# A change to a kernel

A Trainium2 kernel in raw Bass. Each change is traced through the code before it is run; then its result is given, and at the end why.

## The reference

~~~python
import numpy as np
import jax
import jax.numpy as jnp
def _softmax(x, axis=-1):
    return jax.nn.softmax(x, axis=axis)
def _gelu(x):
    return jax.nn.gelu(x, approximate=True)
def _silu(x):
    return jax.nn.silu(x)
def _sigmoid(x):
    return jax.nn.sigmoid(x)
def _layernorm(x, axis=-1, eps=1e-05):
    m = jnp.mean(x, axis=axis, keepdims=True)
    v = jnp.var(x, axis=axis, keepdims=True)
    return (x - m) / jnp.sqrt(v + eps)
def _scatter_add(tgt, idx, src, axis=0):
    return tgt.at[idx].add(src)
def _segment_sum(src, seg, n):
    return jax.ops.segment_sum(src, seg, n)
kernel_name = 'mk_rec_standalone_d1_rec_r8_b4fa67'
def setup_inputs(seed: int=0):
    np.random.seed(seed)
    _w = jnp.asarray
    def _rec_inputs():
        import jax
        import jax.numpy as jnp
        _rk = jax.random.key(seed)
        r_x = -9.29491e-05 + 1.00016 * jax.random.normal(jax.random.fold_in(_rk, 1), (2048, 39, 64), jnp.float32)
        return r_x
    r_x = _rec_inputs()
    def _L0_rec_setup():
        import jax, jax.numpy as jnp
        import numpy as np
        key = jax.random.key(seed)
        ks = jax.random.split(key, 4)
        B, F, D, A = (256, 39, 64, 64)
        x = jax.random.normal(ks[0], (B, F, D), dtype=jnp.float32)
        W_w = jax.random.normal(ks[1], (D, A), dtype=jnp.float32) * (1.0 / np.sqrt(D))
        b_w = jnp.zeros((A,), dtype=jnp.float32)
        W_h = jax.random.normal(ks[2], (A,), dtype=jnp.float32) * (1.0 / np.sqrt(A))
        b_h = jnp.zeros((1,), dtype=jnp.float32)
        W_p = jax.random.normal(ks[3], (D, 1), dtype=jnp.float32) * (1.0 / np.sqrt(D))
        b_p = jnp.zeros((1,), dtype=jnp.float32)
        return {'x': x, 'W_w': W_w, 'b_w': b_w, 'W_h': W_h, 'b_h': b_h, 'W_p': W_p, 'b_p': b_p}
    _L0_rec_all = _L0_rec_setup()
    _L0_rec_in = {k: v for k, v in _L0_rec_all.items() if k in ('W_w', 'b_w', 'W_h', 'b_h', 'W_p', 'b_p')}
    del _L0_rec_all
    return {'r_x': r_x, 'L0_rec_W_w': _L0_rec_in['W_w'], 'L0_rec_b_w': _L0_rec_in['b_w'], 'L0_rec_W_h': _L0_rec_in['W_h'], 'L0_rec_b_h': _L0_rec_in['b_h'], 'L0_rec_W_p': _L0_rec_in['W_p'], 'L0_rec_b_p': _L0_rec_in['b_p']}
def reference(r_x, L0_rec_W_w, L0_rec_b_w, L0_rec_W_h, L0_rec_b_h, L0_rec_W_p, L0_rec_b_p):
    import jax
    import jax.numpy as jnp
    def _L0_rec_ref(x, W_w, b_w, W_h, b_h, W_p, b_p):
        import jax, jax.numpy as jnp
        import numpy as np
        B, F, D = x.shape
        row, col = np.triu_indices(F, k=1)
        ip = x[:, row, :] * x[:, col, :]
        hidden = jax.nn.relu(jnp.einsum('bpd,da->bpa', ip, W_w) + b_w)
        logits = jnp.einsum('bpa,a->bp', hidden, W_h) + b_h[0]
        a = jax.nn.softmax(logits, axis=1)[:, :, None]
        pooled = jnp.sum(a * ip, axis=1)
        return pooled @ W_p + b_p
    y = _L0_rec_ref(r_x, L0_rec_W_w, L0_rec_b_w, L0_rec_W_h, L0_rec_b_h, L0_rec_W_p, L0_rec_b_p)
    return y
_drawn_inputs = setup_inputs
def setup_inputs(seed=0):
    import zlib
    import numpy as np
    out = dict(_drawn_inputs(seed))
    spreads = {'L0_rec_b_w': (0.0, 0.1)}
    factors = {}
    for name, (base, spread) in spreads.items():
        noise = np.random.default_rng([zlib.crc32(name.encode()), seed]).standard_normal(out[name].shape)
        drawn = base * np.exp(spread * noise) if base else spread * noise
        out[name] = jnp.asarray(drawn.astype(out[name].dtype))
    for name, factor in factors.items():
        out[name] = (out[name] * factor).astype(out[name].dtype)
    return out
~~~

## The kernel

This version passes the check below. Lines that stand in the diff are not repeated here, as marked.

~~~python
import concourse.bass as bass
from concourse import mybir
from contextlib import ExitStack
def bass_pairwise_attention_pooling(
    nc: bass.Bass,
    x: bass.AP,
    w_hidden: bass.AP,
    b_hidden: bass.AP,
    w_logit: bass.AP,
    b_logit: bass.AP,
    w_out: bass.AP,
    b_out: bass.AP,
# ... lines 13 to 19 stand in the diff
    BATCHES, FIELDS, D = x.shape
    A = w_hidden.shape[1]
    P = 2 * D
    assert P == 128 and A == D and FIELDS % 2 == 1
    HALF = BATCHES // 2
    OFFSETS = FIELDS // 2
# ... lines 26 to 51 stand in the diff
            return ctx.enter_context(nc.sbuf_tensor(name, shape, dt))
        def ps(name, shape):
            return ctx.enter_context(nc.psum_tensor(name, shape, fp32))
        def sem(name):
# ... lines 56 to 95 stand in the diff
        exps_ready = sem("exps_ready")
        pooled_ready = sem("pooled_ready")
# ... lines 98 to 104 stand in the diff
            def load(unit, slot):
# ... lines 106 to 132 stand in the diff
                    at = 32 * q + 16 * h
                    sp.dma_start(y_dram[q, h, :, :], y_all[at:at + GROUP_STEPS, :],
                                 allow_slow_non_contiguous=True).then_inc(y_stored, 16)
            sp.wait_ge(y_stored, 16 * 2 * QUADS)
        @block.gpsimd
        def _(pool):
            nc.gpsimd.memset(ident[:, :], 0.0).then_inc(ident_ready, 1)
            pool.wait_ge(ident_ready, 1)
            nc.gpsimd.affine_select(out=ident[:, :], in_=ident[:, :], compare_op=ALU.not_equal, fill=1.0,
# ... lines 142 to 283 stand in the diff
                        last = nc.tensor.matmul(z[col:col + A, q % 2, b, 0:cols.stop - cols.start],
                                                w_tiles[row:row + D, col:col + A],
# ... lines 286 to 359 stand in the diff
    import numpy as _np
    import concourse.bacc as _bacc
    from concourse import mybir as _mybir
    from concourse.bass_utils import run_bass_kernel_spmd as _run
    nc = _bacc.Bacc("TRN2", target_bir_lowering=False, num_devices=1)
    arrays, args = {}, []
    for name in _INS:
        a = _np.ascontiguousarray(inputs[name])
        arrays[f"in_{name}_dram"] = a
        args.append(nc.dram_tensor(f"in_{name}_dram", a.shape, _mybir.dt.from_np(a.dtype), kind="ExternalInput").ap())
    for i, (shape, dtype) in enumerate(_OUTS):
        dt = _mybir.dt.from_np(_np.dtype(dtype))
        args.append(nc.dram_tensor(f"out_{i}_dram", shape, dt, kind="ExternalOutput").ap())
    bass_pairwise_attention_pooling(nc, *args)
    r = _run(nc, [arrays], core_ids=[0])
    return r.results[0]["out_0_dram"]
~~~

## The check

Each version is built for the chip and then run in the instruction-level simulator with its race detector on. The run must end, and the outputs must be finite and agree with the reference within bounds. A version can fail by a data race, a semaphore race, a deadlock, NaN or inf, wrong values, a read of memory that it has not written, or a refusal by the build. The simulator fills memory that was never written with NaN and refuses most reads of bytes that still belong to an earlier tile.

## Change 1, to the kernel above

~~~diff
--- before.py
+++ after.py
@@ -13,7 +13,6 @@
     y: bass.AP,
 ):
     fp32 = mybir.dt.float32
-    bf16 = mybir.dt.bfloat16
     ALU = mybir.AluOpType
     ACT = mybir.ActivationFunctionType
     AX = mybir.AxisListType
@@ -26,26 +25,30 @@
     PAIRS = FIELDS * OFFSETS
     WIDE = FIELDS + OFFSETS
     QUADS = 4
-    BODY = 4
+    STEPS = HALF // QUADS
     GROUP_STEPS = P // 2 // QUADS
-    GROUP_BODIES = GROUP_STEPS // BODY
-    GROUPS = HALF // (GROUP_STEPS * QUADS)
-    BODIES = GROUPS * GROUP_BODIES
+    GROUPS = STEPS // GROUP_STEPS
+    GROUP_UNITS = GROUP_STEPS // 2
+    UNITS = STEPS // 2
     UNIT_DUOS = 2 * QUADS
-    UNITS = HALF // UNIT_DUOS
     CHUNKS = UNIT_DUOS // 2
     ROWS = 2 * FIELDS
-    HALF_DUOS = UNIT_DUOS // 2
+    AHEAD = 4
+    SLOTS = 4
+    assert GROUP_UNITS % SLOTS == 0 and GROUP_STEPS % AHEAD == 0
     BANK = 512
     HCOLS = (PAIRS + 1) // 2
     PARTS = (slice(0, HCOLS), slice(HCOLS, PAIRS))
-    ZCOLS = HCOLS + HCOLS % 2
     LOWEST = -3.0e38
-    LOGIT, VALUE, KINDS = (0, 1), 2, 3
-    XCOLS = slice(ZCOLS, ZCOLS + ROWS)
-    assert ZCOLS + ROWS <= BANK
+    XCOLS = slice(0, 2 * ROWS)
+    GCOLS = slice(2 * ROWS, 2 * ROWS + UNIT_DUOS // 2 * WIDE)
+    GROWS = D + FIELDS
+    assert GCOLS.stop <= BANK
     x_rows_dram = x.rearrange("(h c r) f d -> h (r f) c d", h=2, r=2)
     y_dram = y.rearrange("(h g t q) o -> q h t (g o)", h=2, g=GROUPS, q=QUADS)
+    gram = nc.dram_tensor("gram", [BATCHES, FIELDS, WIDE], fp32, kind="Internal").ap()
+    gram_units = gram.rearrange("(h n p j) i w -> h j i n p w", h=2, n=UNITS, j=2)
+    gram_rows = gram.rearrange("(h t q) i w -> h q t (i w)", h=2, q=QUADS)
     ctx = ExitStack()
     with ctx:
         def sb(name, shape, dt=fp32):
@@ -56,40 +59,46 @@
             return ctx.enter_context(nc.semaphore(name))
         w_tiles = sb("w_tiles", [P, P])
         b_col = sb("b_col", [P, 1])
-        head_cols = sb("head_cols", [P, KINDS, 32 + GROUP_STEPS - 1])
-        head_w = sb("head_w", [P, KINDS, BODY, 32])
+        wh_col = sb("wh_col", [P, 1])
+        wp_col = sb("wp_col", [P, 1])
         bh_col = sb("bh_col", [P, 1])
         bp_col = sb("bp_col", [P, 1])
+        head_w = sb("head_w", [P, GROUP_STEPS, 2, 32])
         ident = sb("ident", [ROWS, ROWS])
-        ones_row = sb("ones_row", [1, P], bf16)
-        zero_row = sb("zero_row", [1, HCOLS], bf16)
-        last_row = sb("last_row", [1, HCOLS], bf16)
-        x_rows = sb("x_rows", [ROWS, 2, CHUNKS, 2 * D])
-        x_wide = sb("x_wide", [P, 2, UNIT_DUOS, WIDE])
-        prod = sb("prod", [P, BODY, QUADS, PAIRS])
+        x_rows = sb("x_rows", [ROWS, SLOTS, CHUNKS, 2 * D])
+        x_wide = sb("x_wide", [P, SLOTS, UNIT_DUOS, WIDE])
+        x_scaled = sb("x_scaled", [P, 2, UNIT_DUOS, FIELDS])
+        prod = sb("prod", [P, AHEAD, QUADS, PAIRS])
         hidden = sb("hidden", [P, 2, QUADS, 2, HCOLS])
+        gram_out = sb("gram_out", [P, 2, 2, CHUNKS, WIDE])
+        values = sb("values", [P, 2, 2 * HCOLS])
         neg_max = sb("neg_max", [P, 1])
         exp_bias = sb("exp_bias", [P, 1])
         exps = sb("exps", [P, 2, HCOLS])
-        weighted = sb("weighted", [P, 2, HCOLS])
+        weighted = sb("weighted", [P, 2 * HCOLS])
         exp_sum = sb("exp_sum", [P, 1])
         pooled = sb("pooled", [P, 1])
         inv_sum = sb("inv_sum", [P, 1])
         y_all = sb("y_all", [P, GROUPS])
         z = ps("z", [P, 2, 2, BANK])
-        heads = ps("heads", [P, 2, 2, BANK])
+        logits = ps("logits", [P, 2, BANK])
+        cross = ps("cross", [P, 2, BANK])
         zeroed = sem("zeroed")
         params = sem("params")
+        head_w_ready = sem("head_w_ready")
         ident_ready = sem("ident_ready")
-        x_loaded = [sem("x_loaded0"), sem("x_loaded1")]
+        x_loaded = [sem(f"x_loaded{i}") for i in range(SLOTS)]
         x_transposed = sem("x_transposed")
         x_spread = sem("x_spread")
+        x_scaled_ready = sem("x_scaled_ready")
+        gram_ready = sem("gram_ready")
+        gram_copied = sem("gram_copied")
+        gram_written = [sem(f"gram_written{i}") for i in range(2)]
+        values_loaded = [sem(f"values_loaded{i}") for i in range(2)]
         prod_ready = sem("prod_ready")
         z_claimed = sem("z_claimed")
         z_ready = sem("z_ready")
         hidden_ready = sem("hidden_ready")
-        head_w_ready = sem("head_w_ready")
-        values_done = sem("values_done")
         logits_done = sem("logits_done")
         max_ready = sem("max_ready")
         bias_ready = sem("bias_ready")
@@ -98,7 +107,9 @@
         inv_ready = sem("inv_ready")
         y_ready = sem("y_ready")
         y_stored = sem("y_stored")
-        N_PARAMS = 14
+        N_PARAMS = 12
+        GRAM_DMAS = 4
+        VALUE_DMAS = 2 * QUADS
         block = ctx.enter_context(nc.Block())
         @block.sync
         def _(sp):
@@ -106,27 +117,54 @@
                 for h in range(2):
                     sp.dma_start(x_rows[:, slot, :, h * D:(h + 1) * D],
                                  x_rows_dram[h, :, bass.ds(unit * CHUNKS, CHUNKS), :]).then_inc(x_loaded[slot], 16)
-            load(0, 0)
-            load(1, 1)
-            sp.wait_ge(zeroed, 1)
-            for h in range(2):
-                rows = slice(h * D, (h + 1) * D)
-                for c in range(2):
-                    sp.dma_start(w_tiles[rows, c * A:(c + 1) * A], w_hidden).then_inc(params, 16)
-                sp.dma_start(b_col[rows, :], b_hidden.rearrange("(a o) -> a o", o=1)).then_inc(params, 16)
-                for b, kind in enumerate(LOGIT):
-                    at = GROUP_STEPS - 1 + GROUP_STEPS * (h ^ b)
-                    sp.dma_start(head_cols[rows, kind, at:at + 1],
-                                 w_logit.rearrange("(a o) -> a o", o=1)).then_inc(params, 16)
-                at = GROUP_STEPS - 1 + GROUP_STEPS * h
-                sp.dma_start(head_cols[rows, VALUE, at:at + 1], w_out).then_inc(params, 16)
-            for col, scalar in ((bh_col, b_logit), (bp_col, b_out)):
-                sp.dma_start(col[:, :],
-                             scalar.rearrange("(a o) -> a o", o=1).broadcast_to((P, 1))).then_inc(params, 16)
-            with sp.Fori(1, UNITS // 2) as u:
-                for slot in range(2):
-                    sp.wait_ge(x_transposed, 2 * u + slot - 1)
-                    load(2 * u + slot, slot)
+            def write_gram(unit, slot):
+                sp.wait_ge(gram_copied, unit + 1)
+                for j in range(2):
+                    for h in range(2):
+                        at = (h ^ j) * D
+                        sp.dma_start(gram_units[h, j, :, bass.ds(unit, 1), :, :],
+                                     gram_out[at:at + FIELDS, slot, j, :, :]).then_inc(gram_written[slot], 16)
+            def load_values(g, slot):
+                for written in gram_written:
+                    sp.wait_ge(written, 16 * GRAM_DMAS * (GROUP_UNITS // 2) * (g + 1))
+                for q in range(QUADS):
+                    for h in range(2):
+                        at = 32 * q + GROUP_STEPS * h
+                        first = gram_rows[h, q, bass.ds(GROUP_STEPS * g, GROUP_STEPS), 1:2]
+                        bands = bass.AP(first.tensor, first.offset,
+                                        [first.ap[0], [WIDE + 1, FIELDS], [1, OFFSETS]])
+                        sp.dma_start(values[at:at + GROUP_STEPS, slot, 0:PAIRS].rearrange(
+                            "p (i k) -> p i k", k=OFFSETS), bands).then_inc(values_loaded[slot], 16)
+            for unit in range(SLOTS):
+                load(unit, unit)
+                if unit == 0:
+                    for h in range(2):
+                        rows = slice(h * D, (h + 1) * D)
+                        for c in range(2):
+                            sp.dma_start(w_tiles[rows, c * A:(c + 1) * A], w_hidden).then_inc(params, 16)
+                        for col, vector in ((b_col, b_hidden.rearrange("(a o) -> a o", o=1)),
+                                            (wh_col, w_logit.rearrange("(a o) -> a o", o=1)), (wp_col, w_out)):
+                            sp.dma_start(col[rows, :], vector).then_inc(params, 16)
+                    for col, scalar in ((bh_col, b_logit), (bp_col, b_out)):
+                        sp.dma_start(col[:, :],
+                                     scalar.rearrange("(a o) -> a o", o=1).broadcast_to((P, 1))).then_inc(params, 16)
+            def group(g, pairs, last=False):
+                for m in range(GROUP_UNITS):
+                    unit = GROUP_UNITS * g + m
+                    if not (last and m >= GROUP_UNITS - SLOTS):
+                        sp.wait_ge(x_transposed, unit + 1)
+                        load(unit + SLOTS, m % SLOTS)
+                    if m == GROUP_UNITS - 1 and not (isinstance(g, int) and g < 2):
+                        sp.wait_ge(pooled_ready, g - 1)
+                    write_gram(unit, m % 2)
+                load_values(g, pairs)
+            group(0, 0)
+            group(1, 1)
+            with sp.Fori(1, GROUPS // 2 - 1) as k:
+                group(2 * k, 0)
+                group(2 * k + 1, 1)
+            group(GROUPS - 2, 0)
+            group(GROUPS - 1, 1, last=True)
             sp.wait_ge(y_ready, GROUPS)
             for q in range(QUADS):
                 for h in range(2):
@@ -142,142 +180,164 @@
                                     base=0, pattern=[[-1, ROWS]], channel_multiplier=1).then_inc(ident_ready, 1)
         @block.vector
         def _(dve):
-            nc.vector.memset(ones_row[:, :], 1.0)
-            nc.vector.memset(zero_row[:, :], 0.0)
-            nc.vector.memset(last_row[:, 0:HCOLS - 1], 0.0)
-            nc.vector.memset(last_row[:, HCOLS - 1:HCOLS], LOWEST)
-            nc.vector.memset(z[:, :, 1, PAIRS - HCOLS:ZCOLS], 0.0)
-            nc.vector.memset(head_cols[:, :, :], 0.0).then_inc(zeroed, 1)
-            def multiply(step, e):
-                slot, duo = e // 2, QUADS * (e % 2)
-                x0 = x_wide[:, slot, duo:duo + QUADS, 0:FIELDS]
-                one = bass.AP(x0.tensor, x0.offset, [x0.ap[0], x0.ap[1], [0, OFFSETS], x0.ap[2]])
-                x1 = x_wide[:, slot, duo:duo + QUADS, 1:1 + FIELDS]
-                other = bass.AP(x1.tensor, x1.offset, [x1.ap[0], x1.ap[1], [1, OFFSETS], x1.ap[2]])
-                dve.wait_ge(x_spread, 2 * (step - e) + 4 * (e // 2) + 4)
-                if not (isinstance(step, int) and step < BODY):
-                    dve.wait_ge(values_done, step - BODY + 1)
+            nc.vector.memset(cross[:, :, :], 0.0)
+            nc.vector.memset(z[:, :, 1, PAIRS - HCOLS:HCOLS], 0.0)
+            nc.vector.memset(logits[:, 1, PAIRS - HCOLS:HCOLS], LOWEST)
+            nc.vector.memset(values[:, :, PAIRS:2 * HCOLS], 0.0)
+            nc.vector.memset(head_w[:, :, :, :], 0.0).then_inc(zeroed, 1)
+            def spread(unit, slot):
+                dve.wait_ge(x_transposed, unit + 1)
+                x_cols = cross[:, :, XCOLS].rearrange("p j (r f) -> p j r f", f=FIELDS)
+                wide = x_wide[:, slot, :, :].rearrange("p (j r) f -> p j r f", j=2)
+                nc.vector.tensor_copy(wide[:, :, :, 0:FIELDS], x_cols).then_inc(x_spread, 1)
+                nc.vector.tensor_copy(wide[:, :, :, FIELDS:WIDE], x_cols[:, :, :, 0:OFFSETS]).then_inc(x_spread, 1)
+            def multiply(step, unit, slot, half):
+                x0 = x_wide[:, slot, QUADS * half:QUADS * (half + 1), 0:FIELDS]
+                one = bass.AP(x0.tensor, x0.offset, [x0.ap[0], x0.ap[1], x0.ap[2], [0, OFFSETS]])
+                x1 = x_wide[:, slot, QUADS * half:QUADS * (half + 1), 1:1 + FIELDS]
+                other = bass.AP(x1.tensor, x1.offset, [x1.ap[0], x1.ap[1], x1.ap[2], [1, OFFSETS]])
+                if half == 0:
+                    dve.wait_ge(x_spread, 2 * (unit + 1))
+                if not (isinstance(step, int) and step < AHEAD):
+                    dve.wait_ge(z_ready, QUADS * (step - AHEAD + 1))
                 nc.vector.tensor_tensor(
-                    prod[:, e, :, :].rearrange("p q (k i) -> p q k i", k=OFFSETS), one, other,
+                    prod[:, (2 * slot + half) % AHEAD, :, :].rearrange("p q (i k) -> p q i k", k=OFFSETS), one, other,
                     ALU.mult).then_inc(prod_ready, 1)
-            def pool_group(g):
-                dve.wait_ge(values_done, GROUP_STEPS * (g + 1))
+            def copy_gram(unit, slot, earlier):
+                dve.wait_ge(gram_ready, unit + 1)
+                if not (isinstance(earlier, int) and earlier == 0):
+                    dve.wait_ge(gram_written[slot], 16 * GRAM_DMAS * earlier)
+                nc.vector.tensor_copy(gram_out[0:GROWS, slot, :, :, :],
+                                      cross[0:GROWS, :, GCOLS].rearrange("p j (d w) -> p j d w", w=WIDE)
+                                      ).then_inc(gram_copied, 1)
+            def find_max(g):
                 dve.wait_ge(logits_done, GROUP_STEPS * (g + 1))
-                nc.vector.tensor_reduce(neg_max[:, :], heads[:, 0, :, 0:HCOLS], AX.XY, ALU.max,
+                nc.vector.tensor_reduce(neg_max[:, :], logits[:, :, 0:HCOLS], AX.XY, ALU.max,
                                         negate=True).then_inc(max_ready, 1)
                 dve.wait_ge(max_ready, g + 1)
                 nc.vector.tensor_scalar(exp_bias[:, :], neg_max[:, :], bh_col[:, 0:1], bh_col[:, 0:1],
                                         ALU.subtract, ALU.add).then_inc(bias_ready, 1)
+            def pool_group(g, slot, loads):
                 dve.wait_ge(exps_ready, g + 1)
-                nc.vector.tensor_tensor_reduce(out=weighted[:, :, :], in0=exps[:, :, :],
-                                               in1=heads[:, 1, :, 0:HCOLS], scale=1.0, scalar=0.0,
+                dve.wait_ge(values_loaded[slot], 16 * VALUE_DMAS * loads)
+                nc.vector.tensor_tensor_reduce(out=weighted[:, :], in0=exps[:, :, :].rearrange("p b n -> p (b n)"),
+                                               in1=values[:, slot, :], scale=1.0, scalar=0.0,
                                                op0=ALU.mult, op1=ALU.add, accum_out=pooled[:, :]).then_inc(pooled_ready, 1)
                 nc.vector.reciprocal(inv_sum[:, :], exp_sum[:, :]).then_inc(inv_ready, 1)
                 dve.wait_ge(pooled_ready, g + 1)
                 dve.wait_ge(inv_ready, g + 1)
                 nc.vector.tensor_scalar(y_all[:, bass.ds(g, 1)], pooled[:, :], inv_sum[:, 0:1], bp_col[:, 0:1],
                                         ALU.mult, ALU.add).then_inc(y_ready, 1)
-            def body(v):
-                for e in range(BODY):
-                    multiply(BODY * v + e, e)
-            body(0)
-            body(1)
-            with dve.Fori(2, GROUP_BODIES + 1) as v:
-                body(v)
-            pool_group(0)
-            with dve.Fori(1, GROUPS - 1) as g:
-                with dve.Fori(1, GROUP_BODIES + 1) as w:
-                    body(GROUP_BODIES * g + w)
-                pool_group(g)
-            with dve.Fori(BODIES - GROUP_BODIES + 1, BODIES) as v:
-                body(v)
-            pool_group(GROUPS - 1)
+            def unit_work(unit, slot, earlier, ended=None, parity=0, loads=0):
+                spread(unit, slot)
+                if ended is not None:
+                    find_max(ended)
+                multiply(2 * unit, unit, slot, 0)
+                if not (isinstance(unit, int) and unit < 2):
+                    copy_gram(unit - 2, slot % 2, earlier)
+                if ended is not None:
+                    pool_group(ended, parity, loads)
+                multiply(2 * unit + 1, unit, slot, 1)
+            spread(0, 0)
+            multiply(0, 0, 0, 0)
+            dve.wait_ge(params, 16 * N_PARAMS)
+            for h in range(2):
+                for b in range(2):
+                    first = head_w[h * D:(h + 1) * D, 0, b, GROUP_STEPS * (h ^ b):GROUP_STEPS * (h ^ b) + 1]
+                    spots = bass.AP(first.tensor, first.offset, [first.ap[0], [2 * 32 + 1, GROUP_STEPS], [1, 1]])
+                    w = wh_col[h * D:(h + 1) * D, 0:1]
+                    nc.vector.tensor_copy(spots, bass.AP(w.tensor, w.offset, [w.ap[0], [0, GROUP_STEPS], [1, 1]])
+                                          ).then_inc(head_w_ready, 1)
+            spread(1, 1)
+            multiply(1, 0, 0, 1)
+            multiply(2, 1, 1, 0)
+            multiply(3, 1, 1, 1)
+            unit_work(2, 2, 0)
+            def group(g, parity, loads):
+                for m in range(3, GROUP_UNITS + 3):
+                    unit, earlier = GROUP_UNITS * g + m, GROUP_UNITS // 2 * g + (m - 2) // 2
+                    if m == GROUP_UNITS + 2:
+                        unit_work(unit, m % SLOTS, earlier, ended=g, parity=parity, loads=loads)
+                    else:
+                        unit_work(unit, m % SLOTS, earlier)
+            group(0, 0, 1)
+            with dve.Fori(0, (GROUPS - 2) // 2) as k:
+                group(2 * k + 1, 1, k + 1)
+                group(2 * k + 2, 0, k + 2)
+            for unit in range(UNITS - GROUP_UNITS + 3, UNITS):
+                unit_work(unit, unit % SLOTS, unit // 2 - 1)
+            for unit in (UNITS - 2, UNITS - 1):
+                copy_gram(unit, unit % 2, unit // 2)
+            find_max(GROUPS - 1)
+            pool_group(GROUPS - 1, 1, GROUPS // 2)
         @block.scalar
         def _(act):
-            def spread(unit, slot, half):
-                x_cols = z[:, half, :, XCOLS].rearrange("p b (r f) -> p b r f", f=FIELDS)
-                duos = slice(half * HALF_DUOS, (half + 1) * HALF_DUOS)
-                wide = x_wide[:, slot, duos, :].rearrange("p (b r) f -> p b r f", b=2)
-                if not (isinstance(unit, int) and unit < 2):
-                    act.wait_ge(prod_ready, 2 * unit - 2)
-                nc.scalar.copy(wide[:, :, :, 0:FIELDS], x_cols).then_inc(x_spread, 1)
-                nc.scalar.copy(wide[:, :, :, FIELDS:WIDE], x_cols[:, :, :, 0:OFFSETS]).then_inc(x_spread, 1)
-            def place_heads(w, half):
-                first = head_cols[:, :, bass.ds(GROUP_STEPS - 1 - (BODY * w + 2 * half + 1), 32)]
-                windows = bass.AP(first.tensor, first.offset, [first.ap[0], first.ap[1], [1, 2], [1, 32]])
-                nc.scalar.copy(head_w[:, :, 2 - 2 * half:4 - 2 * half, :], windows).then_inc(head_w_ready, 1)
-            def rectify(step, parity, q, unit=None, slot=None):
+            def scale_x(unit, slot):
+                act.wait_ge(x_spread, 2 * (unit + 1))
+                nc.scalar.mul(x_scaled[:, slot % 2, :, :], x_wide[:, slot, :, 0:FIELDS],
+                              wp_col[:, 0:1]).then_inc(x_scaled_ready, 1)
+            def rectify(step, parity, q):
                 if q == 0 and not (isinstance(step, int) and step < 2):
                     act.wait_ge(logits_done, step - 1)
                 act.wait_ge(z_ready, QUADS * step + q + 1)
-                if unit is not None:
-                    spread(unit, slot, q % 2)
                 nc.scalar.activation(hidden[:, parity, q, :, :], z[:, q % 2, :, 0:HCOLS], ACT.Relu,
                                      bias=b_col[:, 0:1]).then_inc(hidden_ready, 1)
             def exponentials(g):
                 act.wait_ge(bias_ready, g + 1)
-                nc.scalar.activation(exps[:, :, :], heads[:, 0, :, 0:HCOLS], ACT.Exp, bias=exp_bias[:, 0:1],
+                if not (isinstance(g, int) and g == 0):
+                    act.wait_ge(pooled_ready, g)
+                    act.wait_ge(inv_ready, g)
+                nc.scalar.activation(exps[:, :, :], logits[:, :, 0:HCOLS], ACT.Exp, bias=exp_bias[:, 0:1],
                                      accum_out=exp_sum[:, :]).then_inc(exps_ready, 1)
-            def body(group, w, last=False, ended=None):
-                v = GROUP_BODIES * group + w
-                for e in range(BODY):
-                    step = BODY * v + e
+            def group(g, ended=None, last=False):
+                for s in range(GROUP_STEPS):
+                    step = GROUP_STEPS * g + s
                     for q in range(QUADS):
-                        unit, slot = None, None
-                        if e % 2 == 1 and q >= 2 and not (isinstance(v, int) and 2 * v + 3 + e // 2 >= UNITS):
-                            unit, slot = 2 * v + 3 + e // 2, (1 + e // 2) % 2
-                        if not (last and e == BODY - 1):
-                            rectify(step + 1, (e + 1) % 2, q, unit, slot)
-                        if e == 0 and q == 0:
-                            place_heads(w, 1)
-                        if e == 2 and q == 0 and not last:
-                            place_heads(0 if isinstance(w, int) and w == GROUP_BODIES - 1 else w + 1, 0)
-                        if e == 0 and q == 0 and ended is not None:
+                        rectify(step, s % 2, q)
+                        if s == 0 and q == 2 and ended is not None:
                             exponentials(ended)
-            for unit in range(2):
-                act.wait_ge(x_transposed, unit + 1)
-                for half in range(2):
-                    spread(unit, unit % 2, half)
-            act.wait_ge(x_transposed, 3)
-            for half in range(2):
-                spread(2, 0, half)
+                        if s == 0 and q == 3 and isinstance(g, int) and g == 0:
+                            scale_x(1, 1)
+                        if s % 2 == 1 and q == 0 and not (last and (s + 3) // 2 >= GROUP_UNITS):
+                            scale_x(GROUP_UNITS * g + (s + 3) // 2, (s + 3) // 2 % SLOTS)
             act.wait_ge(params, 16 * N_PARAMS)
-            place_heads(0, 0)
-            for q in range(QUADS):
-                rectify(0, 0, q)
-            body(0, 0)
-            with act.Fori(1, GROUP_BODIES - 1) as w:
-                body(0, w)
-            body(0, GROUP_BODIES - 1)
+            scale_x(0, 0)
+            group(0)
             with act.Fori(1, GROUPS - 1) as g:
-                body(g, 0, ended=g - 1)
-                with act.Fori(1, GROUP_BODIES - 1) as w:
-                    body(g, w)
-                body(g, GROUP_BODIES - 1)
-            body(GROUPS - 1, 0, ended=GROUPS - 2)
-            with act.Fori(1, GROUP_BODIES - 2) as w:
-                body(GROUPS - 1, w)
-            body(GROUPS - 1, GROUP_BODIES - 2)
-            body(GROUPS - 1, GROUP_BODIES - 1, last=True)
+                group(g, ended=g - 1)
+            group(GROUPS - 1, ended=GROUPS - 2, last=True)
             exponentials(GROUPS - 1)
         @block.tensor
         def _(pe):
-            def transpose_half(slot, half):
-                for b in range(2):
-                    last = nc.tensor.transpose(z[:, half, b, XCOLS], x_rows[:, slot, 2 * half + b, :], ident[:, :])
-                return last
-            def hidden_layer(step, e, q, slot=None, loads=None):
+            def transpose(unit, slot, loads):
+                if not (isinstance(unit, int) and unit < 3):
+                    pe.wait_ge(gram_copied, unit - 2)
+                pe.wait_ge(x_loaded[slot], 32 * loads)
+                for c in range(CHUNKS):
+                    last = nc.tensor.transpose(cross[:, c // 2, ROWS * (c % 2):ROWS * (c % 2 + 1)],
+                                               x_rows[:, slot, c, :], ident[:, :])
+                last.then_inc(x_transposed, 1)
+            def gram_matrices(unit, slot, spread_units, copied=False):
+                if copied:
+                    pe.wait_ge(gram_copied, unit)
+                pe.wait_ge(x_spread, 2 * spread_units)
+                pe.wait_ge(x_scaled_ready, unit + 1)
+                nc.tensor.sem_inc(z_claimed, 1)
+                for duo in range(UNIT_DUOS):
+                    j, p = duo % 2, duo // 2
+                    for h in range(2):
+                        row, col = h * D, (h ^ j) * D
+                        last = nc.tensor.matmul(
+                            cross[col:col + FIELDS, j, GCOLS.start + p * WIDE:GCOLS.start + (p + 1) * WIDE],
+                            x_scaled[row:row + D, slot % 2, duo, :], x_wide[row:row + D, slot, duo, :],
+                            start=True, stop=True, tile_position=(row, col))
+                last.then_inc(gram_ready, 1)
+            def hidden_layer(step, e, q):
                 if q == 0:
                     pe.wait_ge(prod_ready, step + 1)
                 if not (isinstance(step, int) and QUADS * step + q < 2):
                     pe.wait_ge(hidden_ready, QUADS * step + q - 1)
-                    nc.tensor.sem_inc(z_claimed, 1)
-                if slot is not None:
-                    if q == 2:
-                        pe.wait_ge(x_loaded[slot], 32 * loads)
-                    transposed = transpose_half(slot, q % 2)
-                    if q == 3:
-                        transposed.then_inc(x_transposed, 1)
+                nc.tensor.sem_inc(z_claimed, 1)
                 for b, cols in enumerate(PARTS):
                     for h in range(2):
                         row, col = h * D, (h ^ b) * A
@@ -286,74 +346,50 @@
                                                 prod[row:row + D, e, q, cols],
                                                 start=True, stop=True, tile_position=(row, col))
                 last.then_inc(z_ready, 1)
-            def open_group(g):
-                if not (isinstance(g, int) and g == 0):
-                    pe.wait_ge(pooled_ready, g)
-                for kind in range(2):
-                    for b in range(2):
-                        row = last_row if kind == 0 and b == 1 else zero_row
-                        nc.tensor.matmul(heads[:, kind, b, 0:HCOLS], ones_row[:, :], row[:, :],
-                                         start=True, stop=False, skip_group_check=True)
-            def value_head(e):
+            def logit_head(step, s):
+                pe.wait_ge(hidden_ready, QUADS * (step + 1))
                 for b, cols in enumerate(PARTS):
                     for q in range(QUADS):
-                        last = nc.tensor.matmul(heads[32 * q:32 * q + 32, 1, b, 0:cols.stop - cols.start],
-                                                head_w[:, VALUE, BODY - 1 - e, :], prod[:, e, q, cols],
-                                                start=False, stop=True, skip_group_check=True,
-                                                tile_position=(0, 32 * q))
-                last.then_inc(values_done, 1)
-            def logit_head(step, e):
-                pe.wait_ge(hidden_ready, QUADS * (step + 1))
-                for b, kind in enumerate(LOGIT):
-                    for q in range(QUADS):
-                        last = nc.tensor.matmul(heads[32 * q:32 * q + 32, 0, b, 0:HCOLS - b],
-                                                head_w[:, kind, BODY - 1 - e, :],
-                                                hidden[:, e % 2, q, b, 0:HCOLS - b],
-                                                start=False, stop=True, skip_group_check=True,
+                        last = nc.tensor.matmul(logits[32 * q:32 * q + 32, b, 0:cols.stop - cols.start],
+                                                head_w[:, s, b, :],
+                                                hidden[:, s % 2, q, b, 0:cols.stop - cols.start],
+                                                start=s == 0, stop=True, skip_group_check=True,
                                                 tile_position=(0, 32 * q))
                 last.then_inc(logits_done, 1)
-            def body(v, opens=None, last=False):
-                for e in range(BODY):
-                    step = BODY * v + e
-                    slot, loads = None, None
-                    if e % 2 == 1 and not (isinstance(v, int) and 2 * v + 3 + e // 2 >= UNITS):
-                        slot, loads = (1 + e // 2) % 2, v + 2 + e // 2
-                    for q in range(QUADS):
-                        if q == 2:
-                            if e % 2 == 0:
-                                pe.wait_ge(head_w_ready, 2 * v + 1 + e // 2)
-                            if not (e == 0 and opens is not None):
-                                value_head(e)
-                        if not (last and e == BODY - 1):
-                            hidden_layer(step + 1, (e + 1) % BODY, q, slot if q >= 2 else None, loads)
-                    if e == 0 and opens is not None:
-                        open_group(opens)
-                        value_head(e)
-                    logit_head(step, e)
+            def group(g, last=False):
+                first = isinstance(g, int) and g == 0
+                for s in range(GROUP_STEPS):
+                    step = GROUP_STEPS * g + s
+                    hidden_layer(step, s % AHEAD, 0)
+                    hidden_layer(step, s % AHEAD, 1)
+                    if not (first and s == 0):
+                        if s == 1 and not first:
+                            pe.wait_ge(exps_ready, g)
+                        logit_head(step - 1, (s - 1) % GROUP_STEPS)
+                    hidden_layer(step, s % AHEAD, 2)
+                    hidden_layer(step, s % AHEAD, 3)
+                    unit = GROUP_UNITS * g + s // 2
+                    if first and s == 0:
+                        pe.wait_ge(x_spread, 4)
+                        transpose(2, 2, 1)
+                    if s % 2 == 0:
+                        ahead = UNITS if last and s // 2 + 3 > GROUP_UNITS else unit + 3
+                        gram_matrices(unit, s // 2 % SLOTS, ahead, copied=last and s // 2 + 2 >= GROUP_UNITS)
+                    elif not (last and s // 2 + 3 >= GROUP_UNITS):
+                        m = s // 2 + 3
+                        transpose(unit + 3, m % SLOTS, 2 * g + m // SLOTS + 1)
             pe.wait_ge(ident_ready, 2)
             pe.wait_ge(zeroed, 1)
-            for unit in range(3):
-                pe.wait_ge(x_loaded[unit % 2], 32 * (unit // 2 + 1))
-                if unit > 0:
-                    pe.wait_ge(x_spread, 4 * unit)
-                transpose_half(unit % 2, 0)
-                transpose_half(unit % 2, 1).then_inc(x_transposed, 1)
-            pe.wait_ge(x_spread, 12)
+            transpose(0, 0, 1)
+            pe.wait_ge(x_spread, 2)
+            transpose(1, 1, 1)
             pe.wait_ge(params, 16 * N_PARAMS)
-            for q in range(QUADS):
-                hidden_layer(0, 0, q)
-            body(0, opens=0)
-            with pe.Fori(1, GROUP_BODIES) as v:
-                body(v)
+            pe.wait_ge(head_w_ready, 4)
+            group(0)
             with pe.Fori(1, GROUPS - 1) as g:
-                body(GROUP_BODIES * g, opens=g)
-                with pe.Fori(1, GROUP_BODIES) as w:
-                    body(GROUP_BODIES * g + w)
-            body(BODIES - GROUP_BODIES, opens=GROUPS - 1)
-            with pe.Fori(BODIES - GROUP_BODIES + 1, BODIES - 2) as v:
-                body(v)
-            body(BODIES - 2)
-            body(BODIES - 1, last=True)
+                group(g)
+            group(GROUPS - 1, last=True)
+            logit_head(STEPS - 1, GROUP_STEPS - 1)
 _INS = ['r_x', 'L0_rec_W_w', 'L0_rec_b_w', 'L0_rec_W_h', 'L0_rec_b_h', 'L0_rec_W_p', 'L0_rec_b_p']
 _OUTS = [((2048, 1), 'float32')]
 def kernel(**inputs):
~~~

### Trace

1. Hunks, in order.
 - Constants: STEPS=256, GROUPS=16, GROUP_STEPS=16, GROUP_UNITS=8, UNITS=128, AHEAD=SLOTS=4. ROWS=78, WIDE=58, PAIRS=741, HCOLS=371. XCOLS=0:156, GCOLS=156:388, GROWS=103. A DRAM scratch `gram` appears with two views.
 - Buffers: `head_w`, four-slot `x_rows` and `x_wide`, `x_scaled`, four-slot `prod`, `gram_out`, `values`; PSUM `logits` and `cross` replace `heads`. New semaphores for gram, scaling and values.
 - Sync: parameter loads, x loads, `write_gram`, `load_values`.
 - Vector: spread, multiply, gram copy, max, pooling, building of `head_w`.
 - Scalar: `scale_x`, rectify, exponentials.
 - Tensor: transposes into `cross`, gram matmuls, logit head with `start=s == 0`.

2. Space. PSUM: z is 4 banks, logits 2, cross 2, exactly 8. In SBUF the large ones are prod 47424, hidden 23744, x_rows 8192, x_wide 7424, values 5936, head_w 4096 bytes, far below the limit.

3. Is the pair layout right? `one` repeats x[i] 19 times; `other` reads x_wide[1+i+k]. The largest index is 38+1+18=57, inside WIDE=58, and columns 39..57 hold x[0..18]. Each unordered pair of 39 fields occurs once. The bands read gram element `1 + i*(WIDE+1) + k`, which is row i, column i+1+k: the same pair order.

4. Batch mapping. Chunk c with r gives duo 2c+r in `x_wide`, since `cross[:, c//2, ROWS*(c%2)...]` is seen as (j r). Duo = 4·half+q, so batch in half = 4·step+q, matching `(h t q)`. Gram uses j=duo%2, p=duo//2, and `(h n p j)` gives 8n+2p+j. Output rows sit at (h^j)*D; `write_gram` reads `at = (h ^ j) * D`. These agree.

5. Does `head_w` place logits properly? Partition block c of hidden part b holds half c^b. The diagonal starts at column 16*(h^b) and steps 65 elements per s, giving head_w[s, b, 16*(h^b)+s]. `values` and y use 32q+16h. Four increments meet `wait_ge(head_w_ready, 4)`. The vector copies onto zeroed bytes come after `x_transposed` ≥ 1, which the tensor engine gives only after `zeroed`.

6. Logit accumulation. At s=0 each (b, q) starts its own bank × 32-partition quadrant. The Trainium skill's PSUM page says the start flag clears bits over exactly that region, so the four quadrants do not clear each other. Other rows gain zero. Column 370 of part 1 lies outside the 370 written columns and keeps LOWEST; its exp is 0 and values[741] is 0.

7. Start of `cross`. transpose(0) waits `zeroed`; transpose(1) waits x_spread 2; transpose(2) waits 4; gram(0) waits 2·3=6. Then transpose(3) waits gram_copied 1. Middle: gram(u) waits spreads through u+2, and transpose(u+3) waits copy of gram u. Thus vector reads and tensor writes of the two banks alternate. copy_gram reads partitions 0..102; rows 39..63 of GCOLS were never matmul output but were memset.

8. End of `cross`. In group 15, transpose(127) is at s=9 with gram_copied 125. gram(125) at s=10 waits x_spread 256. gram(126) waits gram_copied 126, gram(127) waits 127. copy_gram(125) is in unit_work(127) after multiply(254), needing z_ready 1004 (step 250); the tensor engine is at step 252. copy_gram(126) follows multiply(255), needing 1008 (step 251). No cycle.

9. Row tiles in one bank: gram h=0 writes column block j·64, h=1 the other block, so different row tiles never write the same bank quadrant within gram.

10. Slot reuse of `x_scaled`: scale_x(2) overwrites slot 0 that gram(0) reads. It comes after rectify(1, q=0), which waits z_ready 5. That matmul follows gram(0), and the TensorE page says matmuls complete in program order. For unit 8, s=13 of group 0 follows gram(6) at s=12. Closed.

11. `x_wide` slot 0 at unit 4: spread(4) waits x_transposed 5, and transpose(4) follows gram(1), hence gram(0) and scale_x(0). `prod`: multiply(4) waits z_ready 4, step 0 finished; slot (2·slot+half)%4 equals step%4, as the tensor side's s%AHEAD.

12. Load counts. x_loaded waits 32·(2g+m//4+1): unit 4 gets 2 loads, unit 127 gets 2·15+1+1=32. Each reload waits the transpose. N_PARAMS: 5 per half, plus 2, is 12.

13. gram semaphores. Four DMAs give 64 per unit and slot. copy_gram(2) in unit_work(4) has earlier=(4-2)//2=1, waits 64. load_values(0) waits 256 on both slots, all that was issued. The next DMA on a slot needs a later gram_copied, so counts cannot be filled early. The maximum is 64·64=4096; the Trainium skill does not say a semaphore's limit.

14. `values` reuse: group g≥2 waits pooled_ready g-1 before load_values. Vector group(2k+1) uses k+1 loads, group(2k+2) uses k+2, the last uses 8. Vector groups 0, then 1..14, cover units 3..122; the tail covers 123..127. Sync groups 0, 1, 2..13, 14, 15.

15. Can the group boundary lock? At step 16 the tensor engine runs q0, q1, then logit_head(15), giving logits_done 16. Vector unit_work(10) has spread(10) from the transpose at s=15, then find_max(0). Scalar waits bias_ready after rectify q=2. hidden(16,3) needs hidden_ready 66, met by q1. multiply(20) needs z_ready 68. gram(8) needs x_spread 22 and x_scaled_ready 9, both issued. copy_gram(8), then pool_group(0) needs exps and values; sync needs gram_copied 8, done in unit_work(9). At step 17, logit_head(16) waits exps_ready 1. It resolves.

16. Scalar hazards: exponentials(g) waits pooled_ready and inv_ready g before overwriting exps and exp_sum. exp_bias is rewritten only after exps_ready. hidden parity waits logits_done step-1, which covers step-2.

17. Legality. Vector multiply has partition plus three free dims. `nc.scalar.mul` takes a [P,1] operand, which the scale field supports. One open form: `gram_units[h, j, :, bass.ds(unit, 1), :, :]` has shape [39,1,4,58] against a source [39,4,58]; element counts and order match, but whether the builder demands equal rank is not shown by the printed lines.

18. Weighing. No race, cycle or value fault was found. The riskiest new access is the tensor writes into `cross` beside vector reads, closed in the steady loop by `pe.wait_ge(gram_copied, unit - 2)` and `pe.wait_ge(x_spread, 2 * spread_units)`, and at the start and end by the waits listed in steps 7 and 8. The residual risk is a build refusal over the shape in step 17. The forecast is a pass.

Verdict before the run: it passes the check (chance of passing: 77 in 100).

### Result

The version passed the check. It also gave the right result on a Trainium2 chip.

## Why change 1 passed

A near version failed with a data race:

~~~text
PsumBankConflict: PSUM bank conflict (core 0): PE WRITE(cross) and the earlier DVE READ(cross) both use PSUM bank 6, partitions 0-31, and nothing orders them: the earlier instruction is DVE instruction #14 and engine PE is only synchronized with DVE instructions through #12.
Prior Instruction I-1093 : DVE TensorCopy out=[dt.float32@x_wide_set+503:[[1856, 128], [58, 8], [1, 19]]] in=[dt.float32@cross_set:[[1024, 128], [512, 2], [39, 4], [1, 19]]]  update:S[x_spread]++1
[cut]
~~~

From that version to this one (the hunks that bear on the fault; 9 others are left out):

~~~diff
--- before.py
+++ after.py
@@ -317,5 +318,7 @@
                                                x_rows[:, slot, c, :], ident[:, :])
                 last.then_inc(x_transposed, 1)
-            def gram_matrices(unit, slot, spread_units):
+            def gram_matrices(unit, slot, spread_units, copied=False):
+                if copied:
+                    pe.wait_ge(gram_copied, unit)
                 pe.wait_ge(x_spread, 2 * spread_units)
                 pe.wait_ge(x_scaled_ready, unit + 1)
@@ -368,8 +371,9 @@
                     unit = GROUP_UNITS * g + s // 2
                     if first and s == 0:
+                        pe.wait_ge(x_spread, 4)
                         transpose(2, 2, 1)
                     if s % 2 == 0:
                         ahead = UNITS if last and s // 2 + 3 > GROUP_UNITS else unit + 3
-                        gram_matrices(unit, s // 2 % SLOTS, ahead)
+                        gram_matrices(unit, s // 2 % SLOTS, ahead, copied=last and s // 2 + 2 >= GROUP_UNITS)
                     elif not (last and s // 2 + 3 >= GROUP_UNITS):
                         m = s // 2 + 3
~~~

The easiest place to break is the early refill of `cross`. In step 0 the tensor engine runs `transpose(2, 2, 1)`, whose `gram_copied` wait is skipped because `unit < 3`. The protection is `pe.wait_ge(x_spread, 4)` just before it: the fourth increment comes from the second copy of `spread(1, 1)`.

The near version lacks that line. Its message names a vector read writing `x_wide_set+503`, and 503 = 464 + 39: slot 1, columns 39 to 57, the second copy of `spread(1, 1)`. Counting from one, five memsets, two copies, one multiply and four `head_w` copies end at #12, so that copy is #14. `pe.wait_ge(head_w_ready, 4)` explains "only synchronized with DVE instructions through #12". The tensor write is `transpose(2, 2, 1)`: the two earlier transposes come before `pe.wait_ge(head_w_ready, 4)`, and `gram_matrices` for unit 0 waits `x_spread` 6. Bank 6 is the first bank of `cross`, after four of `z` and two of `logits`.

The deciding rule, from the message, is that accesses by two engines to one bank and the same partitions must be ordered, and here nothing orders them. The PSUM page of the Trainium skill adds that such overlap raises an error on hardware. Later, transposes wait on `gram_copied` and gram matmuls on `x_spread`. Near the end, where no transpose remains, `copied=last and s // 2 + 2 >= GROUP_UNITS` supplies the copy wait for units 126 and 127.

The trace in hindsight. Step 7 decided it: it lists transpose(2) waiting `x_spread` 4, exactly the order missing in the near version, and step 8 closes the tail at `gram_copied` 126 and 127. The result settles the doubt in step 17: the build accepts the destination with the extra unit dimension. Step 13's open point about a semaphore reaching 64·64 = 4096 did no harm in either the simulator or the chip run. The nine other hunks between the two versions are not printed, and the part of the message shown reports no fault in them.

To carry over. When transposes or matmuls refill PSUM banks that the vector engine is still reading, check the prologue and tail trips separately, where the steady loop's wait is skipped or its carrier instruction is gone. Count which vector instruction each remaining tensor wait really covers.
